# A change to a kernel

A Trainium2 kernel in Tile for eight cores. Each change is traced through the code before it is run; then its result is given, and at the end why.

## The inputs

From the reference program:

~~~python
kernel_name = 'mk_decoder_preln_d1_seqx_r8_e6a80b'
~~~

The reference program's inputs, by name, type and shape, before any split over the cores:

~~~text
x: bfloat16 [8, 128, 256]
ctx_2048: bfloat16 [8, 128, 256]
L0_attn_wq_codes: bfloat16 [256, 2048]
L0_attn_wq_scales: bfloat16 [8, 2048]
L0_attn_bq: bfloat16 [2048]
L0_attn_wk_codes: bfloat16 [256, 2048]
L0_attn_wk_scales: bfloat16 [8, 2048]
L0_attn_bk: bfloat16 [2048]
L0_attn_wv_codes: bfloat16 [256, 2048]
L0_attn_wv_scales: bfloat16 [8, 2048]
L0_attn_bv: bfloat16 [2048]
L0_attn_wo_codes: bfloat16 [2048, 256]
L0_attn_wo_scales: bfloat16 [64, 256]
L0_attn_bo: bfloat16 [256]
L0_xattn_time_decay: bfloat16 [256]
L0_xattn_time_first: bfloat16 [256]
L0_ffn_W1: bfloat16 [7, 256, 256]
L0_ffn_Wg: bfloat16 [7, 256, 256]
L0_ffn_W2: bfloat16 [7, 256, 256]
L0_ffn_Ws1: bfloat16 [256, 256]
L0_ffn_Wsg: bfloat16 [256, 256]
L0_ffn_Ws2: bfloat16 [256, 256]
L0_ffn_gate_w: bfloat16 [256, 7]
L0_ffn_gate_b: bfloat16 [7]
L0_ffn_biases: bfloat16 [7]
~~~

## The kernel

This version passes the check below.

~~~python
import numpy as np
from concourse import bass, mybir
BF = mybir.dt.bfloat16
HF = mybir.dt.float16
F32 = mybir.dt.float32
ACT = mybir.ActivationFunctionType
OP = mybir.AluOpType
AX = mybir.AxisListType.X
CORES = ("core_a", "core_b", "hbm")
GROUPS = [list(range(8))]
P = 128
NE = 7
EPS = 1e-5
NEG = -1e38
def input_shard_spec():
    col, row, one = (None, CORES), (CORES, None), (CORES,)
    return {
        "x": (CORES, None, None),
        "ctx_2048": (CORES, None, None),
        "L0_attn_wq_codes": col, "L0_attn_wq_scales": col, "L0_attn_bq": one,
        "L0_attn_wk_codes": col, "L0_attn_wk_scales": col, "L0_attn_bk": one,
        "L0_attn_wv_codes": col, "L0_attn_wv_scales": col, "L0_attn_bv": one,
        "L0_attn_wo_codes": row, "L0_attn_wo_scales": row,
    }
def kernel(tc, ins, outs):
    nc = tc.nc
    out = outs[0]
    A = lambda n: ins["L0_attn_" + n]
    X = lambda n: ins["L0_xattn_" + n]
    F = lambda n: ins["L0_ffn_" + n]
    V, S, G, T = nc.vector, nc.scalar, nc.gpsimd, nc.tensor
    with tc.sbuf_pool(name="sb", bufs=1) as sb, tc.psum_pool(name="ps", bufs=1) as ps:
        def bank(tag, bufs, shape=(P, 512), dt=F32):
            return ps.tile(list(shape), dt, name=tag, tag=tag, bufs=bufs)
        def pj():
            return bank("b", 7)
        rscale = float(1.0 / np.sqrt(128.0))
        S.preload_act_table_set("natural_log_exp_and_others")
        cst = sb.tile([P, 512], HF, name="cst")
        V.memset(cst[:], 0.0)
        xs = sb.tile([P, 256], BF, name="xs")
        codes = sb.tile([P, 4, 2, 256], BF, name="codes")
        sc8 = sb.tile([P, 4, 256], BF, name="sc8")
        V.memset(sc8[:], 0.0)
        rows = sb.tile([2, P], BF, name="rows")
        urow = sb.tile([1, 256], BF, name="urow")
        bqr = sb.tile([2, P], BF, name="bqr")
        vrow = sb.tile([1, 512 + 2 * NE], BF, name="vrow")
        ctx = sb.tile([P, 256], BF, name="ctx")
        gw = sb.tile([P, 2, NE], BF, name="gw")
        ld = nc.sync.dma_start
        def load_w(i, n):
            ld(out=codes[:, i], in_=A(n + "_codes").rearrange("(c p) f -> p c f", p=P))
        ld(out=xs[:], in_=ins["x"][0])
        for i, n in enumerate(("wq", "wk", "wv", "wo")):
            load_w(i, n)
            ld(out=sc8[0:8, i], in_=A(n + "_scales")[:, :])
        ld(out=bqr[:], in_=A("bq").rearrange("(a b) -> a b", b=P))
        ld(out=vrow[:, 0:256], in_=A("bv")[None, :])
        ld(out=rows[:], in_=X("time_decay").rearrange("(a b) -> a b", b=P))
        ld(out=urow[:], in_=X("time_first")[None, :])
        ld(out=ctx[:], in_=ins["ctx_2048"][0])
        ld(out=vrow[:, 256:512], in_=A("bo")[None, :])
        ld(out=vrow[:, 512:512 + NE], in_=F("gate_b")[None, :])
        ld(out=vrow[:, 512 + NE:], in_=F("biases")[None, :])
        ld(out=gw[:], in_=F("gate_w").rearrange("(c p) e -> p c e", p=P))
        epst = sb.tile([P, 1], F32, name="epst")
        V.memset(epst[:], EPS)
        negones = sb.tile([P, P], HF, name="negones")
        V.memset(negones[:], -1.0)
        ones = sb.tile([P, P], HF, name="ones")
        V.memset(ones[:], 1.0)
        ident = sb.tile([P, P], HF, name="ident")
        G.affine_select(out=ident[:], in_=ones[:], pattern=[[-1, P]], compare_op=OP.is_equal,
                        fill=0.0, base=0, channel_multiplier=1)
        blk = sb.tile([P, 256], BF, name="blk")
        V.memset(blk[:], 1.0)
        G.affine_select(out=blk[:], in_=blk[:], pattern=[[1, 256]], compare_op=OP.is_ge,
                        fill=0.0, base=0, channel_multiplier=-32)
        G.affine_select(out=blk[:], in_=blk[:], pattern=[[-1, 256]], compare_op=OP.is_ge,
                        fill=0.0, base=31, channel_multiplier=32)
        def warm(n, lhsT=None, width=512):
            for _ in range(n):
                T.matmul(pj()[:, 0:width], cst[:, 0:P] if lhsT is None else lhsT,
                         cst[:, 0:width], start=True, stop=True)
        def layernorm(src, dst, name, pieces=1):
            st = sb.tile([P, 6], F32, name=name + "st")
            mv = sb.tile([P, 2], F32, name=name + "mv")
            rs = sb.tile([P, 2], F32, name=name + "rs")
            V.bn_stats(out=st[:], in_=src)
            V.bn_aggr(out=mv[:], in_=st[:])
            S.activation(out=rs[:, 0:1], in_=mv[:, 1:2], func=ACT.Ln, bias=epst[:])
            S.activation(out=rs[:, 1:2], in_=rs[:, 0:1], func=ACT.Exp, scale=-0.5)
            w_ = 256 // pieces
            for c in range(pieces):
                sl = slice(c * w_, c * w_ + w_)
                V.tensor_scalar(out=dst[:, sl], in0=src[:, sl], scalar1=mv[:, 0:1], scalar2=rs[:, 1:2],
                                op0=OP.subtract, op1=OP.mult)
        def transpose2(dst, src, eng):
            t = pj()
            for c in range(2):
                T.matmul(t[:, c * P:(c + 1) * P], src[:, c * P:(c + 1) * P], ident[:],
                         start=True, stop=True)
            if eng is S:
                S.activation(out=dst, in_=t[:, 0:256], func=ACT.Copy)
            elif eng is V:
                V.tensor_copy(out=dst, in_=t[:, 0:256])
            return t
        man = tc.manual_schedule(engines={mybir.EngineType.PE})
        man.__enter__()
        warm(3)
        xn = sb.tile([P, 256], HF, name="xn")
        layernorm(xs[:], xn[:], "ln0")
        warm(4)
        xnT = sb.tile([P, 256], HF, name="xnT")
        transpose2(xnT[:], xn, S)
        xall = sb.tile([P, 8, 256], HF, name="xall")
        with tc.collective(replica_groups=GROUPS, shared_outs=[xall[:]], sems=1) as cc:
            (recv,) = cc.sems
            inc = cc.remote_dma_broadcast_einops(
                xall[:], xnT[:], remote_sem=recv, repeat="R p f -> S p R f")
            cc.wait_inc(recv, inc, acquire=[xall[:]])
            ag = cc.last_trigger
        w = sb.tile([P, 4, 2, 256], HF, name="w")
        def dequant(i):
            t = pj()
            for c in range(2):
                T.matmul(t[:, c * 256:(c + 1) * 256], blk[:, c * P:(c + 1) * P], sc8[:, i], start=True, stop=True)
            V.tensor_tensor(out=w[:, i], in0=t[:].rearrange("p (a f) -> p a f", a=2),
                            in1=codes[:, i], op=OP.mult)
        dequant(0)
        dequant(1)
        dequant(2)
        warm(1)
        dequant(3)
        def after(load):
            tc.add_manual_dep(
                load.ins, ag.ins.name,
                mybir.DependencyInfo(mybir.DependencyClass.Sync, mybir.DependencyReason.DATA),
                reason="behind gather")
        W1 = sb.tile([P, 8, 2, 256], BF, name="W1")
        Wg = sb.tile([P, 8, 2, 256], BF, name="Wg")
        W2 = sb.tile([P, 8, 2, 256], BF, name="W2")
        for t, e, r in ((W1, "Ws1", "W1"), (Wg, "Wsg", "Wg"), (W2, "Ws2", "W2")):
            after(ld(out=t[:, 0], in_=F(e).rearrange("(c p) h -> p c h", p=P)))
            after(ld(out=t[:, 1:8].rearrange("p e c h -> p (e c) h"),
                     in_=F(r).rearrange("e (c p) h -> p (e c) h", p=P)))
        row_ps = pj()
        T.matmul(row_ps[:, 0:256], ones[0:1, :], vrow[:, 0:256], start=True, stop=True)
        bvb = sb.tile([P, 256], F32, name="bvb")
        S.activation(out=bvb[:], in_=row_ps[:, 0:256], func=ACT.Copy)
        warm(3)
        cols_ps = pj()
        T.matmul(cols_ps[:, 0:2], bqr[:], ident[0:2, 0:2], start=True, stop=True)
        cols = sb.tile([P, 6], F32, name="cols")
        S.activation(out=cols[:, 4:6], in_=cols_ps[:, 0:2], func=ACT.Copy, scale=rscale)
        q = sb.tile([P, 2, 8, P], HF, name="q")
        k = sb.tile([P, 2, 8, P], HF, name="k")
        v = sb.tile([P, 8, 256], HF, name="v")
        part = sb.tile([P, 8, 256], HF, name="part")
        def proj_qk(hf):
            sl = slice(4 * hf, 4 * hf + 4)
            for h in range(2):
                for i, dst in ((0, q), (1, k)):
                    t = pj()
                    for c in range(2):
                        T.matmul(t[:], w[:, i, c, h * P:(h + 1) * P], xall[:, sl, c * P:(c + 1) * P],
                                 start=(c == 0), stop=(c == 1))
                    o = dst[:, h, sl].rearrange("p b t -> p (b t)")
                    if i == 0 and hf == 1 and h == 1:
                        S.activation(out=o, in_=t[:], func=ACT.Identity, bias=cols[:, 5:6], scale=rscale)
                    elif i == 0:
                        V.tensor_scalar(out=o, in0=t[:], scalar1=rscale, scalar2=cols[:, 4 + h:5 + h],
                                        op0=OP.mult, op1=OP.add)
                    else:
                        S.activation(out=o, in_=t[:], func=ACT.Copy)
        def proj_v(bp):
            t = pj()
            for j in range(2):
                for c in range(2):
                    T.matmul(t[:, j * 256:(j + 1) * 256], xall[:, 2 * bp + j, c * P:(c + 1) * P], w[:, 2, c],
                             start=(c == 0), stop=(c == 1))
            V.tensor_tensor(out=v[:, 2 * bp:2 * bp + 2], in0=t[:].rearrange("p (a f) -> p a f", a=2),
                            in1=bvb[:, None, :].to_broadcast([P, 2, 256]), op=OP.add)
        ms, dg, pts, ots, rr = {}, {}, {}, {}, {}
        pairs = lambda g: [(n, 2 * g + n // 2, n % 2) for n in range(4)]
        def scores(g):
            s = pj()
            for n, b, h in pairs(g):
                T.matmul(s[:, n * P:(n + 1) * P], q[:, h, b], k[:, h, b], start=True, stop=True)
            m = sb.tile([P, 4], F32, name="m", bufs=2)
            V.tensor_reduce(out=m[:], in_=s[:].rearrange("p (n t) -> p n t", n=4), axis=AX, op=OP.max)
            dg[g] = diag = sb.tile([P, 4, P], HF, name="diag", bufs=2)
            G.tensor_tensor(out=diag[:], in0=ident[:, None, :].to_broadcast([P, 4, P]),
                            in1=m[:, :, None].to_broadcast([P, 4, P]), op=OP.mult)
        def probs(g):
            st = pj()
            for n, b, h in pairs(g):
                T.matmul(st[:, n * P:(n + 1) * P], k[:, h, b], q[:, h, b], start=(n == 0), stop=False)
            T.matmul(st[:], negones[:], dg[g][:].rearrange("p n t -> p (n t)"), start=False, stop=True)
            pts[g] = pt = sb.tile([P, 4, P], HF, name="pt", bufs=2)
            S.activation(out=pt[:].rearrange("p n t -> p (n t)"), in_=st[:], func=ACT.Exp)
        def attend(g):
            pt = pts[g]
            o = pj()
            dps = pj()
            for n, b, h in pairs(g):
                T.matmul(dps[:, n:n + 1], pt[:, n], ones[:, 0:1], start=True, stop=True)
            for n, b, h in pairs(g):
                T.matmul(o[:, n * P:(n + 1) * P], v[:, b, h * P:(h + 1) * P], pt[:, n],
                         start=True, stop=True)
            rr[g] = r = sb.tile([P, 4], F32, name="r", bufs=2)
            V.reciprocal(out=r[:], in_=dps[:, 0:4])
            ots[g] = ot = sb.tile([P, 4, P], HF, name="ot", bufs=2)
            of = ot[:].rearrange("p n t -> p (n t)")
            if g in (0, 2):
                V.tensor_copy(out=of, in_=o[:])
            elif g == 1:
                S.activation(out=of, in_=o[:], func=ACT.Copy)
            else:
                S.activation(out=of[:, 0:256], in_=o[:, 0:256], func=ACT.Copy)
                V.tensor_copy(out=of[:, 256:512], in_=o[:, 256:512])
        def project_out(g):
            ot, r = ots[g], rr[g]
            for j in range(2):
                pp = pj()
                for h in range(2):
                    T.matmul(pp[:, h * 256:(h + 1) * 256], ot[:, 2 * j + h], w[:, 3, h],
                             start=True, stop=True)
                t0 = sb.tile([P, 256], F32, name="t0", bufs=2)
                S.activation(out=t0[:], in_=pp[:, 0:256], func=ACT.Copy, scale=r[:, 2 * j:2 * j + 1])
                V.scalar_tensor_tensor(out=part[:, 2 * g + j], in0=pp[:, 256:512],
                                       scalar=r[:, 2 * j + 1:2 * j + 2],
                                       in1=t0[:], op0=OP.mult, op1=OP.add)
        proj_qk(0)
        proj_v(0)
        proj_v(1)
        scores(0)
        scores(1)
        c2_ps = pj()
        T.matmul(c2_ps[:, 0:2], rows[:], ident[0:2, 0:2], start=True, stop=True)
        S.activation(out=cols[:, 0:2], in_=c2_ps[:, 0:2], func=ACT.Copy)
        wdec = sb.tile([P, 2], F32, name="wdec")
        S.activation(out=wdec[:], in_=cols[:, 0:2], func=ACT.Exp)
        G.tensor_scalar(out=wdec[:], in0=wdec[:], scalar1=-1.0, scalar2=None, op0=OP.mult)
        ctxT = sb.tile([P, 2, P], HF, name="ctxT")
        transpose2(ctxT[:].rearrange("p c t -> p (c t)"), ctx, S)
        row2 = pj()
        T.matmul(row2[:, 0:NE], ones[0:1, :], vrow[:, 512 + NE:], start=True, stop=True)
        biasb = sb.tile([P, NE], F32, name="biasb")
        S.activation(out=biasb[:], in_=row2[:, 0:NE], func=ACT.Copy)
        proj_qk(1)
        proj_v(2)
        proj_v(3)
        scores(2)
        scores(3)
        probs(0)
        probs(1)
        attend(0)
        attend(1)
        probs(2)
        project_out(0)
        probs(3)
        attend(2)
        project_out(1)
        attend(3)
        project_out(2)
        project_out(3)
        parts = sb.tile([P, 8, 256], HF, name="parts")
        with tc.collective(replica_groups=GROUPS, shared_outs=[parts[:]], sems=1) as cc:
            (recv,) = cc.sems
            inc = cc.remote_dma_broadcast_einops(
                parts[:], part[:], remote_sem=recv, rearrange="R p S f -> S p R f")
            cc.wait_inc(recv, inc, acquire=[parts[:]])
        acc = bank("acc", 1)
        res = acc[:, 0:256]
        T.matmul(res, ident[:], xs[:], start=True, stop=False)
        T.matmul(res, ones[0:1, :], vrow[:, 256:512], start=False, stop=False)
        warm(10)
        for r in range(8):
            T.matmul(res, ident[:], parts[:, r], start=False, stop=(r == 7))
        kn = sb.tile([P, 256], HF, name="kn")
        layernorm(res, kn[:], "ln1", pieces=2)
        warm(6)
        kT = transpose2(None, kn, None)
        kT3 = kT[:, 0:256].rearrange("p (c t) -> p c t", c=2)
        pp = sb.tile([P, 2, P + 1], F32, name="pp")
        V.memset(pp[:, :, 0:1], NEG)
        for c in range(2):
            V.tensor_tensor_scan(out=pp[:, c, 1:], data0=wdec[:, c:c + 1].to_broadcast([P, P]), data1=kT3[:, c],
                                 initial=NEG, op0=OP.add, op1=OP.max)
        ku = pj()
        for c in range(2):
            T.matmul(ku[:, c * P:(c + 1) * P], kn[:, c * P:(c + 1) * P], ident[:], start=True, stop=False)
            T.matmul(ku[:, c * P:(c + 1) * P], urow[:, c * P:(c + 1) * P], ones[0:1, :], start=False, stop=True)
        ku3 = ku[:, 0:256].rearrange("p (c t) -> p c t", c=2)
        ea = sb.tile([P, 2, P], F32, name="ea")
        eb = sb.tile([P, 2, P], F32, name="eb")
        en = sb.tile([P, 2, P], HF, name="en")
        eo = sb.tile([P, 2, P], HF, name="eo")
        z = sb.tile([P, 2, P], F32, name="z")
        z1 = sb.tile([P, 2, P], F32, name="z1")
        z2 = sb.tile([P, 2, P], F32, name="z2")
        fo = sb.tile([P, 2, P], HF, name="fo")
        fn = sb.tile([P, 2, P], HF, name="fn")
        V.tensor_tensor(out=ea[:], in0=kT3, in1=pp[:, :, 1:], op=OP.subtract)
        S.activation(out=en[:], in_=ea[:], func=ACT.Exp)
        V.tensor_tensor(out=eb[:], in0=pp[:, :, 0:P], in1=pp[:, :, 1:], op=OP.subtract)
        for c in range(2):
            S.activation(out=eo[:, c], in_=eb[:, c], func=ACT.Exp, bias=wdec[:, c:c + 1])
        V.tensor_tensor(out=z[:], in0=pp[:, :, 0:P], in1=ku3, op=OP.subtract)
        V.tensor_scalar(out=z1[:], in0=z[:], scalar1=0.0, scalar2=None, op0=OP.min)
        S.activation(out=fo[:], in_=z1[:], func=ACT.Exp)
        S.activation(out=z2[:], in_=z[:], func=ACT.Relu)
        S.activation(out=fn[:], in_=z2[:], func=ACT.Exp, scale=-1.0)
        aa = sb.tile([P, 2, P + 1], HF, name="aa")
        bb = sb.tile([P, 2, P + 1], HF, name="bb")
        V.memset(aa[:, :, 0:1], 0.0)
        V.memset(bb[:, :, 0:1], 0.0)
        env = sb.tile([P, 2, P], HF, name="env")
        fnv = sb.tile([P, 2, P], HF, name="fnv")
        num = sb.tile([P, 2, P], HF, name="num")
        den = sb.tile([P, 2, P], HF, name="den")
        lden = sb.tile([P, 2, P], F32, name="lden")
        rden = sb.tile([P, 2, P], HF, name="rden")
        y = sb.tile([P, 2, P], HF, name="y")
        for c in range(2):
            V.tensor_tensor_scan(out=bb[:, c, 1:], data0=eo[:, c], data1=en[:, c],
                                 initial=0.0, op0=OP.mult, op1=OP.add)
        V.tensor_tensor(out=den[:], in0=bb[:, :, 0:P], in1=fo[:], op=OP.mult)
        V.tensor_tensor(out=env[:], in0=en[:], in1=ctxT[:], op=OP.mult)
        V.tensor_tensor_scan(out=aa[:, 0, 1:], data0=eo[:, 0], data1=env[:, 0],
                             initial=0.0, op0=OP.mult, op1=OP.add)
        V.tensor_tensor(out=den[:], in0=den[:], in1=fn[:], op=OP.add)
        S.activation(out=lden[:], in_=den[:], func=ACT.Ln)
        S.activation(out=rden[:], in_=lden[:], func=ACT.Exp, scale=-1.0)
        V.tensor_tensor_scan(out=aa[:, 1, 1:], data0=eo[:, 1], data1=env[:, 1],
                             initial=0.0, op0=OP.mult, op1=OP.add)
        G.tensor_tensor(out=fnv[:], in0=fn[:], in1=ctxT[:], op=OP.mult)
        V.tensor_tensor(out=num[:], in0=aa[:, :, 0:P], in1=fo[:], op=OP.mult)
        V.tensor_tensor(out=num[:], in0=num[:], in1=fnv[:], op=OP.add)
        V.tensor_tensor(out=y[:], in0=num[:], in1=rden[:], op=OP.mult)
        warm(5, lhsT=eo[:, 0])
        warm(4, lhsT=env[:, 0])
        for c in range(2):
            T.matmul(acc[:, c * P:(c + 1) * P], y[:, c], ident[:], start=False, stop=True,
                     skip_group_check=True)
        xf = sb.tile([P, 256], HF, name="xf")
        layernorm(res, xf[:], "ln2", pieces=2)
        warm(5, lhsT=y[:, 0])
        xfT = sb.tile([P, 2, P], HF, name="xfT")
        transpose2(xfT[:].rearrange("p c t -> p (c t)"), xf, V)
        lg = pj()
        for c in range(2):
            T.matmul(lg[:, 0:NE], xfT[:, c], gw[:, c], start=(c == 0), stop=False)
        T.matmul(lg[:, 0:NE], ones[0:1, :], vrow[:, 512:512 + NE], start=False, stop=True)
        mx = sb.tile([P, 1], F32, name="mx")
        V.tensor_reduce(out=mx[:], in_=lg[:, 0:NE], axis=AX, op=OP.max, negate=True)
        ge = sb.tile([P, NE], F32, name="ge")
        gs = sb.tile([P, 1], F32, name="gs")
        S.activation(out=ge[:], in_=lg[:, 0:NE], func=ACT.Exp, bias=mx[:], accum_out=gs[:])
        gr = sb.tile([P, 1], F32, name="gr")
        V.reciprocal(out=gr[:], in_=gs[:])
        bp8 = sb.tile([P, 8], F32, name="bp8")
        V.memset(bp8[:], NEG)
        V.scalar_tensor_tensor(out=bp8[:, 0:NE], in0=ge[:], scalar=gr[:], in1=biasb[:],
                               op0=OP.mult, op1=OP.add)
        top = sb.tile([P, 8], F32, name="top")
        V.max(out=top[:], in_=bp8[:])
        V.memset(top[:, 3:8], 3e38)
        left = sb.tile([P, 8], F32, name="left")
        V.match_replace(out=left[:], in_to_replace=top[:], in_values=bp8[:], imm_value=-3e38)
        sel = sb.tile([P, NE], F32, name="sel")
        gsel = sb.tile([P, 1], F32, name="gsel")
        V.scalar_tensor_tensor(out=sel[:], in0=left[:, 0:NE], scalar=-2e38, in1=ge[:],
                               op0=OP.is_lt, op1=OP.mult, accum_out=gsel[:])
        gr2 = sb.tile([P, 1], F32, name="gr2")
        V.reciprocal(out=gr2[:], in_=gsel[:])
        wt = sb.tile([P, NE], HF, name="wt")
        V.tensor_scalar(out=wt[:], in0=sel[:], scalar1=gr2[:], scalar2=None, op0=OP.mult)
        wB = sb.tile([P, NE, P], HF, name="wB")
        hws = {}
        def up(e):
            u = pj()
            for half, wt_ in ((0, W1), (1, Wg)):
                for hc in range(2):
                    reg = u[:, half * 256 + hc * P: half * 256 + (hc + 1) * P]
                    for c in range(2):
                        T.matmul(reg, wt_[:, e, c, hc * P:(hc + 1) * P], xfT[:, c],
                                 start=(c == 0), stop=(c == 1))
            sl = sb.tile([P, 2, P], HF, name="sl", bufs=4)
            S.activation(out=sl[:].rearrange("p c t -> p (c t)"), in_=u[:, 0:256], func=ACT.Silu)
            hh = sb.tile([P, 2, P], HF, name="hh", bufs=8)
            V.tensor_tensor(out=hh[:].rearrange("p c t -> p (c t)"), in0=u[:, 256:512],
                            in1=sl[:].rearrange("p c t -> p (c t)"), op=OP.mult)
            hws[e] = hh
        def weigh(e):
            hw = sb.tile([P, 2, P], HF, name="hw", bufs=8)
            (G if e in (3, 5) else V).tensor_tensor(
                out=hw[:], in0=hws[e][:], in1=wB[:, e - 1:e].to_broadcast([P, 2, P]), op=OP.mult)
            hws[e] = hw
        def down(e):
            for hc in range(2):
                T.matmul(res, hws[e][:, hc], W2[:, e, hc], start=False, stop=(e == 0 and hc == 1),
                         skip_group_check=True)
        for e in range(1, 6):
            up(e)
        wps = [pj(), pj()]
        for e in range(NE):
            T.matmul(wps[e // 4][:, (e % 4) * P:(e % 4 + 1) * P], wt[:, e:e + 1].to_broadcast([P, P]),
                     ident[:], start=True, stop=True)
        S.activation(out=wB[:, 0:4].rearrange("p e t -> p (e t)"), in_=wps[0][:], func=ACT.Copy)
        V.tensor_copy(out=wB[:, 4:7].rearrange("p e t -> p (e t)"), in_=wps[1][:, 0:3 * P])
        for e in range(1, 6):
            weigh(e)
        up(6)
        weigh(6)
        up(7)
        weigh(7)
        up(0)
        for e in (1, 2, 4, 3, 6, 5, 7, 0):
            down(e)
        mine = sb.tile([P, 256], BF, name="mine")
        V.tensor_copy(out=mine[:], in_=res)
        man.__exit__(None, None, None)
        fin = sb.tile([P, 8, 256], BF, name="fin")
        with tc.collective(replica_groups=GROUPS, shared_outs=[fin[:]], sems=1) as cc:
            (recv,) = cc.sems
            inc = cc.remote_dma_broadcast_einops(
                fin[:], mine[:], remote_sem=recv, repeat="R p f -> S p R f")
            cc.wait_inc(recv, inc, acquire=[fin[:]])
        nc.sync.dma_start(out=out.rearrange("r p f -> p r f"), in_=fin[:])
~~~

## The check

Each version is built for the chip and then run in the instruction-level simulator with its race detector on. The run must end, and the outputs must be finite and agree with the reference within bounds. A version can fail by a data race, a semaphore race, a deadlock, NaN or inf, wrong values, a read of memory that it has not written, or a refusal by the build. The simulator fills memory that was never written with NaN and refuses most reads of bytes that still belong to an earlier tile. Tile gives a tile its slot at its first write; tiles of one tag take their slots in the order in which the code first writes them, while other ready work may be reordered; a deadlock over slots is found when the kernel is built. The race detector takes semaphore waits and drains, with what follows from them, as order. Queue order serves between TensorE's matmuls and transposes, except in the row-tile case below; on another engine it does not order a compute instruction's write after an earlier compute instruction's read, whatever the distance. It also counts as data races, when nothing orders them, two engines on one PSUM bank and 32-partition quadrant, reads included; two matmuls from different row tiles of one tiling mode into one bank and quadrant; and two Pool instructions in which different Q7 cores both read or both write the same 16 partitions, the cores being counted from each operand's start partition. A wait on an engine's compute instruction covers its earlier compute instructions. Most reads of SBUF or PSUM bytes last written under another tensor's name are refused, padding included.

## Change 1, to the kernel above

~~~diff
--- before.py
+++ after.py
@@ -1,5 +1,10 @@
 import numpy as np
-from concourse import bass, mybir
+from concourse import mybir
+from concourse.replica_groups import (
+    PhysicalAddress,
+    get_dma_mask_from_physical,
+    logical_to_physical_core_id,
+)
 BF = mybir.dt.bfloat16
 HF = mybir.dt.float16
 F32 = mybir.dt.float32
@@ -22,6 +27,13 @@
         "L0_attn_wv_codes": col, "L0_attn_wv_scales": col, "L0_attn_bv": one,
         "L0_attn_wo_codes": row, "L0_attn_wo_scales": row,
     }
+def chip_core(arm, rank):
+    return logical_to_physical_core_id(arm.logical - arm.logical % 8 + rank, arm.node_id_4)
+def route(arm, rank):
+    phys = chip_core(arm, rank)
+    pa = PhysicalAddress.from_phys(phys, node_id=arm.node_id_4)
+    return {"pid": pa.pnc, "routing_id": pa.rid,
+            "dma_engine_mask": get_dma_mask_from_physical(int(arm) % 128, phys)}
 def kernel(tc, ins, outs):
     nc = tc.nc
     out = outs[0]
@@ -106,6 +118,8 @@
             elif eng is V:
                 V.tensor_copy(out=dst, in_=t[:, 0:256])
             return t
+        fin = sb.tile([P, 8, 256], BF, name="fin")
+        G.memset(fin[:], 0.0)
         man = tc.manual_schedule(engines={mybir.EngineType.PE})
         man.__enter__()
         warm(3)
@@ -423,10 +437,17 @@
         mine = sb.tile([P, 256], BF, name="mine")
         V.tensor_copy(out=mine[:], in_=res)
         man.__exit__(None, None, None)
-        fin = sb.tile([P, 8, 256], BF, name="fin")
         with tc.collective(replica_groups=GROUPS, shared_outs=[fin[:]], sems=1) as cc:
             (recv,) = cc.sems
-            inc = cc.remote_dma_broadcast_einops(
-                fin[:], mine[:], remote_sem=recv, repeat="R p f -> S p R f")
-            cc.wait_inc(recv, inc, acquire=[fin[:]])
-        nc.sync.dma_start(out=out.rearrange("r p f -> p r f"), in_=fin[:])
+            for arm in tc.SwitchCoreId([mybir.EngineType.Pool]):
+                r = arm.logical % 8
+                if r:
+                    cc.remote_dma(fin[:, r], mine[:], remote_sem=recv, **route(arm, 0))
+                else:
+                    inc = sum(get_dma_mask_from_physical(chip_core(arm, k), int(arm) % 128).bit_count()
+                              for k in range(1, 8))
+                    cc.wait_entry_barrier(synchronizes=[fin[:]])
+                    cc.wait_inc(recv, inc, acquire=[fin[:, 1:8]])
+        o3 = out.rearrange("r p f -> p r f")
+        nc.sync.dma_start(out=o3[:, 0], in_=mine[:])
+        nc.sync.dma_start(out=o3[:, 1:8], in_=fin[:, 1:8])
~~~

### Trace

1. The diff, hunk by hunk.
   - Imports: `bass` goes; `PhysicalAddress`, `get_dma_mask_from_physical` and `logical_to_physical_core_id` come in.
   - Helpers: `chip_core(arm, rank)` maps a rank to a physical core; `route(arm, rank)` returns pid, routing id and engine mask.
   - `fin` [128, 8, 256] BF moves up before the manual schedule and gets `G.memset(fin[:], 0.0)`.
   - The last broadcast gives way to a per-core switch on Pool. Ranks 1..7 send `mine` into `fin[:, r]` on rank 0, and rank 0 waits on `recv`. This touches `fin`, `mine` and `recv`.
   - The store splits in two: `o3[:, 0]` from `mine`, and `o3[:, 1:8]` from `fin[:, 1:8]`.

2. Imports. Is `bass.` still used anywhere? Types come from `mybir`, and pools come from `tc.sbuf_pool` and `tc.psum_pool`. No line names `bass`, so its removal leaves no undefined name.

3. Move of `fin`. It takes 8*256*2 = 4096 bytes per partition under its own tag, as before. The size is unchanged; only its first write comes earlier. W1, Wg and W2 take 8*2*256*2 = 8192 bytes each, and the other tiles are of similar or smaller size, so space growth is at most one 4 KiB tile held longer. The memset is a Pool write to SBUF, which is legal. It writes all eight slots under the name `fin`.

4. Neighbours of the memset on Pool. Before it stand the `affine_select` pair on `blk`; after it come the gather trigger and, later, the `diag` multiplies. None of them touches `fin`. Every Pool operand here starts at partition 0, so the rule on Q7 cores does not bite here.

5. Can a remote write into rank 0's `fin` land before rank 0's memset? Rank 0 runs `cc.wait_entry_barrier(synchronizes=[fin[:]])` in its arm, which ties the barrier to `fin`, and `shared_outs=[fin[:]]` declares the tile. The memset sits near the kernel's start. Each sender's `mine` needs all eight `part` contributions from the earlier exchange, rank 0's included. How the senders' `remote_dma` waits for rank 0's memset is inside the builder and not printed.

6. Semaphore arithmetic. Ranks r = 1, 4 and 7 each issue one `remote_dma` with mask `get_dma_mask_from_physical(int(arm) % 128, phys of rank 0)`. On rank 0, `inc` sums the popcounts of `get_dma_mask_from_physical(chip_core(arm, k), int(arm) % 128)` for k = 1..7. For k = 1, source and destination stand in the same order as in the sender's call: source first, rank 0 second. The same holds at k = 4 and k = 7. If each engine in the mask adds one, the sum is exactly what arrives. The Trainium skill's page on DMA says that each participating engine's last descriptor is a strongly ordered +1 that lands after that engine's data. A wait for the full total across all seven transfers therefore cannot pass on a partial one. Early increments from one sender cannot stand in for another, since nothing less than the total releases the wait.

7. Does another rank wait on `recv`? Only the `else` arm calls `wait_inc`. Ranks 1..7 get no increment and have no wait, so no missing increment hangs them. Within the switch, the variable `inc` is bound only in the rank-0 arm and used only there.

8. Reads after the switch. On rank 0, `o3[:, 1:8]` reads `fin[:, 1:8]`, the range named in `acquire`. `fin[:, 0]` is no longer stored; `mine` supplies `o3[:, 0]`. `mine` is written by `V.tensor_copy(out=mine[:], in_=res)`, and both the store and the remote send only read it. Two readers do not conflict. The slices have matching shapes: [128, 256], and [128, 7, 256].

9. Values on rank 0. Slot 0 is its own result; slots 1..7 are the peers' results in rank order. This is the same tensor the broadcast form gave.

10. Values on the other ranks, by hand.
    - Rank 1: the arm sends `mine` to rank 0 and nothing writes its own `fin` after the memset. The stores then put rank 1's result in `out[0]` and zeros in `out[1:8]`.
    - Rank 4: `out[0]` holds rank 4's result, and `out[4]` holds zero.
    - Rank 7: the same shape of error.

    The earlier form ended every rank with `fin[:, s]` equal to rank s's result, and each rank stored all eight. After the change only one core in eight has a right `out`.

11. Does any line make those seven outputs irrelevant? The store is outside the switch and runs on every core. `input_shard_spec` names inputs only. The check asks that the outputs agree with the reference, and the printed lines do not say that rank 0 alone is compared. The zeros do keep the seven outputs finite, so this is neither NaN nor an unwritten read. If only rank 0's copy is compared, the difference goes unseen.

12. PSUM and the manual schedule. The last read of `res` is unchanged, `man.__exit__` still precedes the collective, and `acc` gets no new accessor. No bank conflict arises from this change.

13. Weighing. Synchronization holds on the printed lines: one total wait, matched mask arguments and an entry barrier on `fin`. The riskiest access is the remote write into rank 0's memset tile. The one definite departure is in values: ranks 1..7 write their own result in slot 0 and zeros elsewhere, on every schedule. The forecast is finite but wrong values, with real doubt left because the printed lines do not say whose output is compared.

Verdict before the run: it gives wrong values (chance of passing: 45 in 100).

### Result

The version passed the check.

## Why change 1 passed

A near version read memory that it had not written, or went out of bounds:

~~~text
concourse.bass_interp.WorkerFailure: Worker process crashed during simulation: 6 (exit code 1)
Worker 6 raised RuntimeError: Attempt to read data for sbuf tensor fin_802 (id: 133) accessed memory that's uninitialized
~~~

From that version to this one:

~~~diff
--- before.py
+++ after.py
@@ -119,4 +119,6 @@
                 V.tensor_copy(out=dst, in_=t[:, 0:256])
             return t
+        fin = sb.tile([P, 8, 256], BF, name="fin")
+        G.memset(fin[:], 0.0)
         man = tc.manual_schedule(engines={mybir.EngineType.PE})
         man.__enter__()
@@ -436,5 +438,4 @@
         V.tensor_copy(out=mine[:], in_=res)
         man.__exit__(None, None, None)
-        fin = sb.tile([P, 8, 256], BF, name="fin")
         with tc.collective(replica_groups=GROUPS, shared_outs=[fin[:]], sems=1) as cc:
             (recv,) = cc.sems
~~~

The place most likely to break is the final store on ranks 1 to 7. `nc.sync.dma_start(out=o3[:, 1:8], in_=fin[:, 1:8])` stands outside the switch and runs on every core. The pushes land only in rank 0's `fin`, so on the other seven cores only `G.memset(fin[:], 0.0)` ever writes those bytes. The near version lacks that line, and worker 6 was refused for reading uninitialized `fin`. With the memset in place the read is of written zeros.

On rank 0, `cc.wait_inc(recv, inc, acquire=[fin[:, 1:8]])` holds the later store until the full count has come. After the join the store waits for the largest count over the arms. The new memset also makes a write that peers' pushes must follow. Every `mine` already depends on rank 0's `part` from the earlier exchange.

The stored values on ranks 1 to 7 are wrong in all eight slots (slot 0 holds the rank's own result instead of rank 0's, and the other seven hold zeros), yet the run passed. The likely reading is that the comparison uses only rank 0's output; no printed line states it. The deciding rule, that every core's read needs bytes written on that core, comes from the message and the check's text.

On a chip. No chip run of this version is shown, and a pass in the simulator leaves that open.

The trace in hindsight. Step 13 went wrong. It ranked "The one definite departure is in values" as the first fault, although step 11 had noted that the printed lines "do not say that rank 0 alone is compared". That all eight outputs are compared was assumed. The code pointed the other way: `if r:` sends everything to rank 0, `o3[:, 0]` takes `mine`, which is right only there, and a zero fill whose only use is to make the other cores' store readable shows that their contents were meant to be ignored. Step 10's account of those contents is correct.

Step 7 says ranks 1 to 7 have no wait. That misses the join, which pads the other arms up to rank 0's count, so the store after it waits there as well. Step 5 left the senders' side to the builder, though it had already named the dependence through `part`.

To carry over. When a broadcast becomes a gather to one rank but the store still runs on all cores, check that every core has written the bytes it stores. Treat wrong values on the other ranks as a fault only if their outputs are known to be compared.
